# Two-stage gated graph message passing with scatter-add and normalised node updates

A Trainium2 kernel in raw Bass, and a series of changes to it. Each change is traced through the code, then its result is given.

The kernel runs two stages over `NBLOCK` = 49 blocks of `BE` = 512 edges, each block cut into four tiles of 128. GpSimd gathers node rows by indirect DMA and adds each block's message sums into `agg0` and `agg1` in DRAM, while the sync queue loads chunks, keys and features. TensorE sums edges with equal keys through the matrix `same`; stage one builds it by comparison on the vector engine, and stage two from dot products of sign rows (`key_dots`) that `same1_copy` turns into 0 or 1 on the scalar engine. The PSUM pair `ps_k`, two banks each, is shared by `ps_c`, `ps_l`, `ps_dots` and the `k` matmuls of stage two. Every order between engines is a hand-written semaphore count.

## The inputs

The reference program's inputs, by name, type and shape:

~~~text
x: float32 [100000, 48]
src: int32 [25000]
dst: int32 [25000]
edge_attr_40: float32 [25000, 40]
edge_type_8: int32 [25000]
edge_weight: float32 [25000]
edge_weight1: float32 [25000, 1]
node_type_119: int32 [100000]
node_vec: float32 [100000]
L0_gnn_W1: float32 [48, 40]
L0_gnn_b1: float32 [48]
L0_gnn_W2: float32 [48, 48]
L0_gnn_b2: float32 [48]
L0_gnn_emb: float32 [119, 32]
L0_gnn_adaptW: float32 [32, 32]
L0_gnn_gamma: float32 [48]
L0_gnn_beta: float32 [48]
L1_gnn_weight1: float32 [8, 48, 48]
L1_gnn_weight2: float32 [8, 48, 48]
L1_gnn_bias1: float32 [48]
L1_gnn_bias2: float32 [48]
~~~

## The kernel

This version passes the check below. Parts that the changes do not touch are left out, as marked.

~~~python
from contextlib import ExitStack
import concourse.bass as bass
from concourse import mybir
import numpy as np
F32 = mybir.dt.float32
I32 = mybir.dt.int32
BF16 = mybir.dt.bfloat16
ALU = mybir.AluOpType
ACT = mybir.ActivationFunctionType
AX_X = mybir.AxisListType.X
P = 128
N = 100000
E = 25000
H = 48
RAD = 40
NREL = 8
NTYPE = 119
GEMB = 32
CUTOFF = 6.0
EPS = 1e-5
TILES = 4
BE = TILES * P
NBLOCK = -(-E // BE)
COLS = NBLOCK * TILES
NR = 16
NP = NBLOCK * P * NR
NT = NP + TILES * P
NULL = N
assert NULL < NP
TW = H + 2
AW = H + 1
XW = 2 * AW
G = TILES + NR
LO = 2 * P
NHI = NP // LO
assert NHI * LO == NP
CW1 = NREL * H
KC = CW1 // P
OFF = -1.0e30
HALF = 64
PC = NR * H
HR = NR // 2
KEPT = PC + 2 * G
AHEAD = 34
ARRIVE = 8
LAG = 18
LAG1 = 4
AHEAD1 = 6
FIRST = 4
BEHIND = 2
STEPS = 14
PRERUN = FIRST + 2 * STEPS
T2S = 3
SKEW = 4
ROUNDS = NBLOCK + SKEW
assert SKEW % 2 == 0 and SKEW > T2S
FILLS = 14
RUN = 788
assert NT * XW % (FILLS * RUN) == 0
SLOTS = 4
RES = 38
POOL_SET = 16
CONSTS = 13
GROUP = 4
NBITS = 32
assert GROUP * NBITS == P
GROUPS = -(-NBLOCK // GROUP)
APART = -2.0 * NBITS
def place(t):
    return sum(P * (u + 1) for u in range(t))
WIN = place(TILES)
def build(nc, table, both, xt_in_dram, xn_in_dram, types, edge_src, edge_dst, src_rows, dst_rows, edge_feat, dist, norm, rel,
          w1t, b1, w2b, embt, adaptt, gamma, beta, rw1, rb1, rw2, rb2, out):
    agg0 = nc.dram_tensor("agg0", [2 * NT, AW], F32).ap()
    agg1 = nc.dram_tensor("agg1", [NT, H], F32).ap()
    kept = nc.dram_tensor("kept", [NBLOCK, P, KEPT], F32).ap()
    x_mid = nc.dram_tensor("x_mid", [NBLOCK, P, PC], F32).ap()
    low = nc.dram_tensor("low", [NBLOCK, BE], BF16).ap()
# ... lines 79 to 84 left out
    with ExitStack() as ctx:
        def sb(name, shape, dt=F32):
            return ctx.enter_context(nc.sbuf_tensor(name, shape, dt))
        def sem(name):
            return ctx.enter_context(nc.semaphore(name))
        def ring_of(make, n, name, *args):
            return [make(f"{name}_{s}", *args) for s in range(n)]
        def pair_of(make, name, *args):
            return ring_of(make, 2, name, *args)
# ... lines 94 to 152 left out
        with ExitStack() as stage_one:
            def sb1(name, shape, dt=F32):
                return stage_one.enter_context(nc.sbuf_tensor(name, shape, dt))
# ... lines 156 to 209 left out
        def x_rows(b):
            if b < NBLOCK - RES:
                return x2[b % 2][:, :, :]
            at = (NBLOCK - 1 - b) * NR
            return x_res[:, at:at + G, :]
# ... lines 215 to 224 left out
        def psum(name, shape):
            return ctx.enter_context(nc.psum_tensor(name, shape, F32))
# ... lines 227 to 230 left out
        ps_flat = ps_qs[:, :, :].rearrange("p a n -> p (a n)")
        v = ps_flat[:, 0:G * H].rearrange("p (r h) -> p r h", h=H)
        ktot = ps_flat[:, G * H:G * H + G]
        yrstd = ps_flat[:, G * H + G:G * H + 2 * G]
        ps_sums1 = ps_m[:, BE // 2:BE // 2 + TILES * H]
        ps_k = pair_of(psum, "ps_k", [P, 2, 512])
        ps_c = ps_k[0]
        ps_l = [ps_k[1][:, a, 0:NHI] for a in range(2)]
        ps_h1 = ps_m[0:H, :]
        ps_dots = [ps_k[1][:, 0, 0:P], ps_k[1][:, 0, P:3 * P], ps_k[1][:, 1, 0:3 * P], ps_k[1][:, 0, 0:BE]]
        ps_gate = ps_s[:, BE // 2:BE // 2 + TILES * H]
        keys_in = pair_of(sem, "keys_in")
        nodes_in = ring_of(sem, ARRIVE, "nodes_in")
        rows_in = pair_of(sem, "rows_in")
        feat_in = pair_of(sem, "feat_in")
        lows_in = pair_of(sem, "lows_in")
        xt_in = pair_of(sem, "xt_in")
        xn_in = pair_of(sem, "xn_in")
        kept_stored = pair_of(sem, "kept_stored")
# ... lines 250 to 268 left out
        S = {n: sem(n) for n in names}
        def need(eng, semaphore, value):
            if value > 0:
                eng.wait_ge(semaphore, value)
        def uses(b, slots):
            return b // slots + 1
        def rows_of(i):
            return slice(0 if i < NBLOCK else TILES, G if i >= SKEW else TILES)
        def chunk_uses(i):
            return len(range(i, SKEW - 1, -T2S))
        blk = ctx.enter_context(nc.Block())
        @blk.sync
        def _(sp):
            def bc(a, n):
                return a.rearrange("(o n) -> o n", o=1).to_broadcast([P, n])
            def load_feat(b):
                need(sp, S["h1_done"], b - 1)
                sp.dma_start(feat[b % 2][:, :], edge_feat[b]).then_inc(feat_in[b % 2], 16)
            def load_rows(b):
                need(sp, S["same_done"], b - 1)
                sp.dma_start(rows[b % 2][:, :], src_rows[b:b + 1, :].to_broadcast([P, BE])).then_inc(rows_in[b % 2], 16)
            def load_lows(b):
                need(sp, S["low_hot_done"], b - 1)
                sp.dma_start(lows[b % 2][:, :], low[b:b + 1, :].to_broadcast([P, BE])).then_inc(lows_in[b % 2], 16)
            def load_xt(c):
                need(sp, S["c_done"], c - 1)
                need(sp, S["dc_done"], c - 1)
                sp.dma_start(xt[c % 2][0:2 * H, 0:HR // 2 * P], xt_in_dram[c]).then_inc(xt_in[c % 2], 16)
                sp.dma_start(xn[c % 2][:, :], xn_in_dram[c]).then_inc(xn_in[c % 2], 16)
# ... lines 298 to 353 left out
            def load_wide(i):
                s = i % T2S
                if i - T2S >= SKEW:
                    sp.wait_ge(S["x2_done"], i - T2S + 1)
                sp.dma_start(t2[s][:, TILES:G, :].rearrange("p r w -> p (r w)"), wide_chunks[i - SKEW]).then_inc(chunk_in[s], 16)
            def load_kept(i):
                s = i % T2S
                sp.wait_ge(S["x2_done"], i - T2S + 1)
                sp.dma_start(kept_in[s][:, TILES * H:TILES * H + KEPT], kept[i - SKEW]).then_inc(kept_got[s], 16)
            def load_keys(k):
                need(sp, S["signs_done"], k - 1)
                for q in range(GROUP):
                    b = min(k * GROUP + q, NBLOCK - 1)
                    sp.dma_start(rows[k % 2][q * NBITS:(q + 1) * NBITS, :],
                                 dst_rows[b:b + 1, :].to_broadcast([NBITS, BE])).then_inc(keys_in[k % 2], 16)
# ... lines 369 to 385 left out
            def load_mid(b):
                if b < NBLOCK - RES:
                    sp.dma_start(x_last[b % SLOTS][:, :], x_mid[b]).then_inc(last_in[b % SLOTS], 16)
# ... lines 389 to 400 left out
        def _(pool):
            def room(b):
                need(pool, S["hdst_done"], b - AHEAD + 1)
                need(pool, S["weight_done"], b - AHEAD + 1)
            def gather(b):
                room(b)
                for t in range(TILES):
                    gather_tile(b, t)
            def gather_tile(b, t):
                s = b % AHEAD
                c = b * TILES + t
                if t == 0:
                    need(pool, nodes_in[b % ARRIVE], 16 * TILES * (b // ARRIVE))
                pool.indirect_dma_start(nodes[s][:, t, :], None, table,
                                        bass.IndirectOffsetOnAxis(ap=dst_all[:, c:c + 1], axis=0)).then_inc(nodes_in[b % ARRIVE], 16)
# ... lines 416 to 418 left out
            nc.gpsimd.iota(iota_lo[:, :], pattern=[[P, 2]], base=0, channel_multiplier=1,
                           allow_small_or_imprecise_dtypes=True).then_inc(S["pool_set"], 1)
            nc.gpsimd.iota(bit_of[:, :], pattern=[[0, 1]], base=0, channel_multiplier=1).then_inc(S["pool_set"], 1)
            pool.wait_ge(S["idx_in"], 32)
            gather(0)
            nc.gpsimd.iota(iota_hi[:, :], pattern=[[1, NHI]], base=0, channel_multiplier=0,
                           allow_small_or_imprecise_dtypes=True).then_inc(S["pool_set"], 1)
            nc.gpsimd.iota(iota_type[:, :], pattern=[[1, NTYPE]], base=0, channel_multiplier=0,
                           allow_small_or_imprecise_dtypes=True).then_inc(S["pool_set"], 1)
            nc.gpsimd.iota(iota_rel[:, :], pattern=[[1, NREL]], base=0, channel_multiplier=0,
                           allow_small_or_imprecise_dtypes=True).then_inc(S["pool_set"], 1)
            nc.gpsimd.iota(turn0_all[:, :], pattern=[[0, NBLOCK], [2 * P, TILES]], base=2 * NP + 1, channel_multiplier=2,
                           allow_small_or_imprecise_dtypes=True).then_inc(S["pool_set"], 1)
            nc.gpsimd.iota(turn1_all[:, :], pattern=[[0, NBLOCK], [P, TILES]], base=NP, channel_multiplier=1,
                           allow_small_or_imprecise_dtypes=True).then_inc(S["pool_set"], 1)
            nc.gpsimd.memset(gate_in[0][:, :], 1.0).then_inc(S["pool_set"], 1)
            nc.gpsimd.memset(gate_in[1][:, :], 1.0).then_inc(S["pool_set"], 1)
# ... lines 436 to 450 left out
            def add0(b, t):
                c = b * TILES + t
                if t == 0:
                    need(pool, S["added0"], 16 * c)
                pool.indirect_dma_start(agg0, bass.IndirectOffsetOnAxis(ap=once[b % LAG][:, t:t + 1], axis=0),
                                        sums[b % LAG][:, t, :], None, compute_op=ALU.add).then_inc(S["added0"], 16)
            for b in range(1, FIRST):
                gather(b)
# ... lines 459 to 475 left out
            def gather_wide(b, t):
                c = b * TILES + t
                if t == 0:
                    need(pool, S["x2_done"], b - T2S + 1)
                pool.indirect_dma_start(t2[b % T2S][:, t, :], None, wide,
                                        bass.IndirectOffsetOnAxis(ap=src_all[:, c:c + 1], axis=0)).then_inc(ends_in[b % T2S], 16)
            def add1(b, t):
                c = b * TILES + t
                if t == 0:
                    pool.wait_ge(S["once1_done"], b + 1)
                    pool.wait_ge(S["sums1_copied"], b + 1)
                    need(pool, S["added1"], 16 * c)
                pool.indirect_dma_start(agg1, bass.IndirectOffsetOnAxis(ap=once1[b % LAG1][:, t:t + 1], axis=0),
                                        sums1[b % LAG1][:, t, :], None, compute_op=ALU.add).then_inc(S["added1"], 16)
            for b in range(AHEAD1):
                for t in range(TILES):
# ... lines 492 to 500 left out
        @blk.tensor
        def _(pe):
            mm = nc.tensor.matmul
            pe.wait_ge(S["consts_in"], 16 * CONSTS)
            mm(ps_t[0:GEMB, 0:NTYPE], adaptt_sb[:, :], embt_sb[:, :], start=True, stop=True).then_inc(S["pe_set"], 1)
            pe.wait_ge(S["vec_set"], 1)
            mm(ps_q[0:NTYPE, 0:NTYPE], ada[:, :], embt_sb[:, :], start=True, stop=True).then_inc(S["pe_set"], 1)
            pe.wait_ge(S["pool_set"], POOL_SET + 6)
            pe.wait_ge(S["vec_set"], 4)
            def centred(c):
                need(pe, xt_in[c % 2], 16 * uses(c, 2))
                need(pe, S["rl_done"], c)
                need(pe, S["sqd_done"], c)
                for q in range(HR // 2):
                    last = mm(ps_c[:, 0, q * 2 * H:(q + 1) * 2 * H], xt[c % 2][0:2 * H, q * P:(q + 1) * P], centre[:, :],
                              start=True, stop=True)
                last.then_inc(S["c_done"], 1)
            def lookup(b, t):
                if t == 0:
                    pe.wait_ge(S["low_hot_done"], b + 1)
                need(pe, S["zsel_done"], b * TILES + t - 1)
                mm(ps_l[t % 2], low_hot[:, 0, t * P:(t + 1) * P], types_lo[:, 0, :], start=True, stop=False)
                mm(ps_l[t % 2], low_hot[:, 1, t * P:(t + 1) * P], types_lo[:, 1, :], start=False,
                   stop=True).then_inc(S["low_done"], 1)
            def h1(b):
                pe.wait_ge(feat_in[b % 2], 16 * uses(b, 2))
                need(pe, S["gate_in_done"], b)
                mm(ps_h1, w1t_sb[:, :], feat[b % 2][:, :], start=True, stop=True).then_inc(S["h1_done"], 1)
            def sums_within(ps, width, kept_same, m):
                for t in range(TILES):
                    for v in range(t, TILES):
                        at = place(v) + t * P
                        last = mm(ps[:, t * width:(t + 1) * width], kept_same[:, at:at + P], m[:, v, :],
                                  start=(v == t), stop=(v == TILES - 1))
                return last
            def sums0(b):
                pe.wait_ge(S["msg_done"], b + 1)
                pe.wait_ge(S["weight_done"], b + 1)
                pe.wait_ge(S["same_done"], b + 1)
                need(pe, S["sums_copied"], b)
                pe.wait_ge(S["glog_done"], b + 1)
                sums_within(ps_s, AW, same[b % 2], msg[b % 2]).then_inc(S["sums_done"], 1)
            h1(0)
            for t in range(TILES):
                lookup(0, t)
            centred(0)
            for b in range(NBLOCK):
                if b + 1 < NBLOCK:
                    lookup(b + 1, 0)
                    lookup(b + 1, 1)
                pe.wait_ge(S["onehot_done"], b + 1)
                need(pe, S["onehot_t_done"], b)
                for t in range(TILES):
                    last = nc.tensor.transpose(ps_t[0:NTYPE, t * P:(t + 1) * P], onehot[:, t, :], ident[:, :])
                last.then_inc(S["turned_t_done"], 1)
                if b > 0:
                    sums0(b - 1)
                pe.wait_ge(S["onehot_t_done"], b + 1)
                need(pe, S["logit_done"], b)
                for t in range(TILES):
                    last = mm(ps_q[:, t * NTYPE:(t + 1) * NTYPE], onehot_t[:, t * P:(t + 1) * P], q_sb[:, :], start=True, stop=True)
                last.then_inc(S["q_done"], 1)
                if b + 1 < NBLOCK:
                    lookup(b + 1, 2)
                    lookup(b + 1, 3)
                pe.wait_ge(S["gate_in_done"], b + 1)
                need(pe, S["sums_copied"], b)
                for t in range(TILES):
                    last = mm(ps_gate[:, t * H:(t + 1) * H], gate_in[b % 2][0:H + 1, t * P:(t + 1) * P], w2b_sb[0:H + 1, :],
                              start=True, stop=True)
                last.then_inc(S["gate_done"], 1)
                if b + 1 < NBLOCK:
                    h1(b + 1)
                    centred(b + 1)
            sums0(NBLOCK - 1)
            pe.wait_ge(S["rw1_in"], 3 * 16)
            pe.wait_ge(S["rb1_in"], 2 * 16 * NREL)
            def key_dots(b, t):
                at = slice(b % GROUP * NBITS, (b % GROUP + 1) * NBITS)
                bits = signs[b // GROUP % 2]
                mm(ps_dots[t], bits[at, t * P:(t + 1) * P], bits[at, 0:(t + 1) * P], start=True, stop=False)
                mm(ps_dots[t][:, t * P:(t + 1) * P], ident_bf[:, :], later[:, :], start=False, stop=True).then_inc(S["dots_done"], 1)
            for b in range(2, NBLOCK + 3):
                e, f = b - 2, b - 3
# ... lines 585 to 596 left out
                    for t in range(TILES // 2):
                        last = nc.tensor.transpose(ps_t[:, BE // 2 + t * P:BE // 2 + (t + 1) * P], msg1_t[:, t * P:(t + 1) * P], ident[:, :])
                    last.then_inc(S["m1t_done"], 1)
                if e < NBLOCK:
                    pe.wait_ge(S["h2t_copied"], e + 1)
                    for k in range(KC):
                        if k == 0:
                            need(pe, S["relu2_done"], e)
                        if k == 1:
                            need(pe, S["same1_done"], TILES * e)
                        if k == 2:
                            pe.wait_ge(S["relu0_done"], e + 1)
                        for h in range(2):
                            last = mm(ps_k[k % 2][:, h, 0:BE // 2], rw1_sb[HALF * h:HALF * h + H + NREL, k * P:(k + 1) * P],
                                      h2_t[HALF * h:HALF * h + H + NREL, :], start=True, stop=True)
                        last.then_inc(S[f"k{k}_done"], 1)
                if f >= 0:
                    pe.wait_ge(S["same1_done"], TILES * (f + 1))
                    pe.wait_ge(S["msg1_done"], f + 1)
                    need(pe, S["sums1_copied"], f)
                    pe.wait_ge(S["m1_copied"], f + 1)
                    sums_within(ps_sums1, H, same[f % 2], msg1).then_inc(S["sums1_done"], 1)
                if e < NBLOCK:
                    pe.wait_ge(S["signs_done"], e // GROUP + 1)
                    pe.wait_ge(S["relu1_done"], e + 1)
                    for t in range(TILES - 1):
                        key_dots(e, t)
                    need(pe, S["m1_copied"], e)
                    for k in range(KC):
                        pe.wait_ge(S[f"relu{k}_done"], e + 1)
                        for h in range(2):
                            last = mm(ps_m[HALF * h:HALF * (h + 1), 0:BE // 2], rw2_sb[:, k, :], hid1[:, k, h, :],
                                      start=(k == 0), stop=(k == KC - 1))
                    last.then_inc(S["m1_done"], 1)
                    pe.wait_ge(S["same1_done"], TILES * e + 2)
                    key_dots(e, TILES - 1)
        @blk.scalar
        def _(act):
            A = nc.scalar.activation
            act.wait_ge(S["pool_set"], POOL_SET)
            act.wait_ge(S["vec_set"], 5)
            A(cw_b[:, :], cw_a[:, :], ACT.Sin, bias=half_pi[:, :], scale=-float(np.pi) / CUTOFF).then_inc(S["act_set"], 1)
            act.wait_ge(S["consts_in"], 16 * CONSTS)
            def hidden(c):
                s = c % 2
                act.wait_ge(S["c_done"], c + 1)
                need(act, S["pc_done"], c - 1)
                need(act, S["var_d_done"], c - 1)
                A(sqd[s][:, 0:HR, :].rearrange("p r f -> p (r f)"), ps_c[:, 0, 0:HR * H], ACT.Square)
                A(rl[s][:, 0:HR, :].rearrange("p r f -> p (r f)"), ps_c[:, 0, 0:HR * H], ACT.Relu)
                act.wait_ge(S["dc_done"], c + 1)
                A(sqd[s][:, HR:NR, :], dc[:, :, :], ACT.Square).then_inc(S["sqd_done"], 1)
                A(rl[s][:, HR:NR, :], dc[:, :, :], ACT.Relu).then_inc(S["rl_done"], 1)
            def gate_hidden(b):
                act.wait_ge(S["h1_done"], b + 1)
                need(act, S["gate_done"], b - 1)
                A(gate_in[b % 2][0:H, :], ps_h1, ACT.Silu, bias=b1_sb[0:H, :], scale=1.0).then_inc(S["gate_in_done"], 1)
            def sums0_copy(b):
                act.wait_ge(S["sums_done"], b + 1)
                need(act, S["added0"], 16 * TILES * (b - LAG + 1))
                nc.scalar.copy(sums[b % LAG][:, :, :].rearrange("p t w -> p (t w)"), ps_s[:, 0:TILES * AW]).then_inc(S["sums_copied"], 1)
            gate_hidden(0)
            hidden(0)
            for b in range(NBLOCK):
                act.wait_ge(nodes_in[b % ARRIVE], 16 * TILES * uses(b, ARRIVE))
                need(act, S["sums_done"], b - 1)
                nc.scalar.copy(msg[b % 2][:, :, H:AW], nodes[b % AHEAD][:, :, H:H + 1]).then_inc(S["weight_done"], 1)
                act.wait_ge(S["ec_done"], b + 1)
                need(act, S["var_e_done"], b)
# ... lines 666 to 678 left out
            sums0_copy(NBLOCK - 1)
            def same1_copy(b, t):
                act.wait_ge(S["dots_done"], b * TILES + max(t + 1, 2))
                if t == 0:
                    need(act, S["sums1_done"], b - 1)
                    need(act, S["turned1_done"], b)
                n = P * (t + 1)
                A(same[b % 2][:, place(t):place(t) + n], ps_dots[t], ACT.Relu, bias=1.0 - NBITS,
                  accum_out=ahead1[:, t:t + 1]).then_inc(S["same1_done"], 1)
            for b in range(-1, ROUNDS):
                a, e, f = b + 1, b - 1, b - 2
# ... lines 690 to 709 left out
                if 0 <= f < NBLOCK:
                    act.wait_ge(S["k0_done"], f + 1)
                    need(act, S["m1_done"], f)
                    A(hid1[:, 0, :, :], ps_k[0][:, :, 0:BE // 2], ACT.Relu).then_inc(S["relu0_done"], 1)
                if 0 <= e < NBLOCK:
                    act.wait_ge(S["cen_done"], e + 1)
                    need(act, S["evar_done"], e)
                    A(sq[:, :, :], cen[:, :, :], ACT.Square).then_inc(S["sq_done"], 1)
                if 0 <= f < NBLOCK:
                    act.wait_ge(S["k1_done"], f + 1)
                    A(hid1[:, 1, :, :], ps_k[1][:, :, 0:BE // 2], ACT.Relu).then_inc(S["relu1_done"], 1)
                    act.wait_ge(S["k2_done"], f + 1)
                    A(hid1[:, 2, :, :], ps_k[0][:, :, 0:BE // 2], ACT.Relu).then_inc(S["relu2_done"], 1)
                if 0 <= b:
                    act.wait_ge(S["y_done"], b + 1)
                    need(act, S["yssq_done"], b)
                    A(ysq[:, r, :], y[:, r, :], ACT.Square).then_inc(S["ysq_done"], 1)
                if 0 <= f < NBLOCK:
                    same1_copy(f, 0)
                    same1_copy(f, 1)
                if a < NBLOCK:
                    act.wait_ge(S["avar_done"], a + 1)
                    need(act, kept_got[a % T2S], 16 * chunk_uses(a))
                    var_at = TILES * H + PC + G
                    A(kept_in[a % T2S][:, var_at - G:var_at - G + TILES], kept_in[a % T2S][:, var_at:var_at + TILES], ACT.Sqrt, bias=eps[:, :],
                      scale=1.0 / H).then_inc(S["astd_done"], 1)
                if 0 <= e < NBLOCK:
                    act.wait_ge(S["evar_done"], e + 1)
                    need(act, S["erstd_done"], e)
# ... lines 739 to 741 left out
                    need(act, S["yrstd_done"], b)
                    A(ystd[:, r], yvar[:, r], ACT.Sqrt, bias=eps_sq[:, :], scale=1.0 / H).then_inc(S["ystd_done"], 1)
                if 0 <= e < NBLOCK:
                    act.wait_ge(S["erstd_done"], e + 1)
                    need(act, S["h2t_done"], e)
                    for t in range(TILES):
                        last = A(h2[:, t, 0:H], cen[:, t, :], ACT.Relu, scale=erstd[:, t:t + 1])
                    last.then_inc(S["h2_done"], 1)
                if 0 <= f < NBLOCK:
                    same1_copy(f, 2)
                    act.wait_ge(S["m1_done"], f + 1)
                if 0 <= g < NBLOCK:
                    act.wait_ge(S["sums1_done"], g + 1)
                    need(act, S["added1"], 16 * TILES * (g - LAG1 + 1))
                    nc.scalar.copy(sums1[g % LAG1][:, :, :].rearrange("p t w -> p (t w)"), ps_sums1).then_inc(S["sums1_copied"], 1)
                if 0 <= f < NBLOCK:
                    need(act, S["m1t_done"], f)
                    nc.scalar.copy(msg1_t[:, :], ps_m[:, 0:BE // 2]).then_inc(S["m1_copied"], 1)
                    same1_copy(f, 3)
            for b in range(NBLOCK):
                s = b % SLOTS
                act.wait_ge(S["out_done"], b + 1)
                act.dma_start(out_chunks[b], out_sb[s][:, :]).then_inc(out_stored[s], 16)
        @blk.vector
        def _(dve):
            V = nc.vector
            def cols(a, n):
                return a.unsqueeze(2).to_broadcast([P, a.shape[1], n])
            def each(a, n):
                return a.unsqueeze(1).to_broadcast([P, n, a.shape[1]])
            dve.wait_ge(S["src_in_done"], 16)
            V.tensor_scalar(low_int[:, :], src_in[:, :], LO - 1, None, ALU.bitwise_and).then_inc(S["low_set"], 1)
            dve.wait_ge(S["low_set"], 1)
            V.tensor_copy(low_sb[:, :], low_int[:, :]).then_inc(S["low_set"], 1)
            dve.wait_ge(S["types_in_done"], 16)
            V.tensor_copy(types_lo[:, :, :].rearrange("p k n -> p (k n)"), types_in[:, :])
            dve.wait_ge(S["idx_in"], 32)
            V.tensor_scalar(hi_int[:, :], src_all[:, :], 8, None, ALU.logical_shift_right).then_inc(S["keys_set"], 1)
            V.tensor_scalar(key_all[:, :], src_all[:, :], 2.0, 1.0, ALU.mult, ALU.add).then_inc(S["keys_set"], 1)
            dve.wait_ge(S["keys_set"], 2)
            V.tensor_copy(hi_all[:, :], hi_int[:, :]).then_inc(S["keys_set"], 1)
            dve.wait_ge(S["pool_set"], POOL_SET)
            V.tensor_tensor(turn0_all[:, :], turn0_all[:, :], key_all[:, :], ALU.subtract).then_inc(S["keys_set"], 1)
            V.tensor_tensor(turn1_all[:, :], turn1_all[:, :], dst_all[:, :], ALU.subtract).then_inc(S["keys_set"], 1)
            dve.wait_ge(S["consts_in"], 16 * CONSTS)
            dve.wait_ge(S["pe_set"], 1)
            V.tensor_copy(ada[:, :], ps_t[0:GEMB, 0:NTYPE]).then_inc(S["vec_set"], 1)
            dve.wait_ge(S["pe_set"], 2)
            V.tensor_copy(q_sb[:, :], ps_q[0:NTYPE, 0:NTYPE]).then_inc(S["vec_set"], 1)
            V.tensor_copy(bias_rows[:, :, :], each(rb2_b[:, :], NR)).then_inc(S["vec_set"], 1)
            dve.wait_ge(S["pool_set"], POOL_SET + 4)
            V.tensor_copy(ident_bf[:, :], ident[:, :])
            V.tensor_scalar(bit_of[:, :], bit_of[:, :], NBITS - 1, None, ALU.bitwise_and)
            V.tensor_scalar(later[:, :], upto[:, BE - P:BE], -APART, APART, ALU.mult, ALU.add)
            V.tensor_tensor(centre[:, :], centre[:, :], ident[0:2 * H, 0:2 * H], ALU.add).then_inc(S["vec_set"], 1)
            V.tensor_scalar(cw_all[:, :], dist_sb[:, :], -1.0, CUTOFF, ALU.mult, ALU.min).then_inc(S["act_set"], 1)
            V.tensor_scalar(cw_b[:, :], dist_sb[:, :], CUTOFF, None, ALU.min).then_inc(S["act_set"], 1)
            dve.wait_ge(S["act_set"], 2)
            V.tensor_tensor(cw_a[:, :], cw_all[:, :], cw_b[:, :], ALU.max).then_inc(S["vec_set"], 1)
            def low_masks(b):
                dve.wait_ge(lows_in[b % 2], 16 * uses(b, 2))
                need(dve, S["low_done"], b * TILES)
                for k in range(2):
                    last = V.tensor_scalar(low_hot[:, k, :], lows[b % 2][:, :], iota_lo[:, k:k + 1], None, ALU.is_equal)
                last.then_inc(S["low_hot_done"], 1)
            def type_of(b, t):
                c = b * TILES + t
                dve.wait_ge(S["low_done"], c + 1)
                V.scalar_tensor_tensor(out=junk_l[:, t * NHI:(t + 1) * NHI], in0=iota_hi[:, :], scalar=hi_all[:, c:c + 1], in1=ps_l[t % 2],
                                       op0=ALU.is_equal, op1=ALU.mult, accum_out=zs_all[:, c:c + 1]).then_inc(S["zsel_done"], 1)
            dve.wait_ge(S["keys_set"], 5)
            low_masks(0)
            for t in range(TILES):
                type_of(0, t)
            dve.wait_ge(S["act_set"], 3)
            V.tensor_scalar(cw_a[:, :], cw_b[:, :], 1.0, 0.5, ALU.add, ALU.mult).then_inc(S["act_set"], 1)
            dve.wait_ge(S["act_set"], 4)
            V.scalar_tensor_tensor(out=cw_all[:, :], in0=dist_sb[:, :], scalar=CUTOFF, in1=cw_a[:, :],
                                   op0=ALU.is_lt, op1=ALU.mult).then_inc(S["act_set"], 1)
            dve.wait_ge(S["act_set"], 5)
            dve.wait_ge(S["pool_set"], POOL_SET + 6)
            def same_up_to(b, keys, counts, t0=0, t1=TILES):
                for t in range(t0, t1):
                    n = P * (t + 1)
                    at = place(t)
                    last = V.scalar_tensor_tensor(out=same[b % 2][:, at:at + n], in0=rows[b % 2][:, 0:n],
                                                  scalar=keys[:, b * TILES + t:b * TILES + t + 1], in1=upto[:, BE - n:BE],
                                                  op0=ALU.is_equal, op1=ALU.mult, accum_out=counts[:, t:t + 1])
                return last
            def dense_sum(c):
                dve.wait_ge(xn_in[c % 2], 16 * uses(c, 2))
                V.tensor_reduce(dsum[:, :], xn[c % 2][:, :].rearrange("p (r f) -> p r f", f=H), AX_X, ALU.add).then_inc(S["dsum_done"], 1)
            def dense_centre(c):
                dve.wait_ge(S["dsum_done"], c + 1)
                need(dve, S["rl_done"], c)
                need(dve, S["sqd_done"], c)
                V.scalar_tensor_tensor(out=dc[:, :, :], in0=cols(dsum[:, :], H), scalar=-1.0 / H,
                                       in1=xn[c % 2][:, :].rearrange("p (r f) -> p r f", f=H), op0=ALU.mult, op1=ALU.add).then_inc(S["dc_done"], 1)
            dense_sum(0)
            dense_centre(0)
            for b in range(NBLOCK):
# ... lines 843 to 870 left out
                V.scalar_tensor_tensor(out=turned[:, :], in0=ahead[:, :], scalar=1.0, in1=turn0_all[:, at:at + TILES], op0=ALU.is_gt,
                                       op1=ALU.mult).then_inc(S["turned_done"], 1)
                V.tensor_tensor(coef[:, :], node[:, :, H:H + 1].rearrange("p t o -> p (t o)"), cw_all[:, at:at + TILES],
                                ALU.mult).then_inc(S["coef_done"], 1)
                dve.wait_ge(S["rl_done"], b + 1)
                V.tensor_reduce(rsum[:, :], rl[s][:, :, :], AX_X, ALU.add).then_inc(S["rsum_done"], 1)
# ... lines 877 to 884 left out
                V.scalar_tensor_tensor(out=kept_out[s][:, 0:PC].rearrange("p (r f) -> p r f", r=NR), in0=cols(rsum[:, :], H),
                                       scalar=-1.0 / H, in1=rl[s][:, :, :], op0=ALU.mult, op1=ALU.add).then_inc(S["pc_done"], 1)
                dve.wait_ge(S["std_done"], b + 1)
                V.reciprocal(rstd[:, :], kept_out[s][:, PC:PC + TILES]).then_inc(S["rstd_done"], 1)
# ... lines 889 to 897 left out
                dve.wait_ge(S["coef_done"], b + 1)
                V.tensor_tensor(coef_r[:, :], coef[:, :], rstd[:, :], ALU.mult).then_inc(S["coef_r_done"], 1)
                if b + 1 < NBLOCK:
                    type_of(b + 1, 2)
# ... lines 902 to 906 left out
                V.scalar_tensor_tensor(out=hdst[:, :, :], in0=ec[:, :, :], scalar=0.0, in1=cols(coef_r[:, :], H), op0=ALU.max,
                                       op1=ALU.mult).then_inc(S["hdst_done"], 1)
                dve.wait_ge(S["hdst_done"], b + 1)
                dve.wait_ge(S["glog_done"], b + 1)
                V.tensor_tensor(raw[:, :, :], glog[:, :, :], hdst[:, :, :], ALU.mult).then_inc(S["raw_done"], 1)
                dve.wait_ge(S["raw_done"], b + 1)
                V.tensor_reduce(msum[:, :], raw[:, :, :], AX_X, ALU.add).then_inc(S["msum_done"], 1)
# ... lines 914 to 918 left out
            ST, ES = S2 + PC, S2 + PC + G
            for b in range(-1, ROUNDS):
# ... lines 921 to 931 left out
                if yes:
                    if dense:
                        dve.wait_ge(chunk_in[b % T2S], 16 * chunk_uses(b))
                    V.tensor_scalar(tot[:, r], on[:, r, XW - 1:XW].rearrange("p r o -> p (r o)"), 1e-8, None, ALU.max).then_inc(S["tot_done"], 1)
                if a < NBLOCK:
                    dve.wait_ge(ends_in[a % T2S], 16 * TILES * uses(a, T2S))
# ... lines 938 to 944 left out
                if yes:
# ... lines 946 to 948 left out
                    if edges:
                        dve.wait_ge(S["astd_done"], b + 1)
                    V.tensor_tensor(ktot[:, r], rtot[:, r], kin[:, ST:ST + G][:, r], ALU.mult).then_inc(S["ktot_done"], 1)
                if a < NBLOCK:
                    dve.wait_ge(S["asum_done"], a + 1)
                    need(dve, S["arl_done"], a)
                    V.scalar_tensor_tensor(out=ac[:, :, :], in0=cols(asum[:, :], H), scalar=-1.0 / H, in1=on_a[:, 0:TILES, 0:H],
                                           op0=ALU.mult, op1=ALU.add).then_inc(S["ac_done"], 1)
                if yes:
                    dve.wait_ge(S["ktot_done"], b + 1)
                    need(dve, S["x2_done"], b)
                    V.tensor_tensor(v[:, r, :], on[:, r, AW:AW + H], cols(ktot[:, r], H), ALU.mult).then_inc(S["u_done"], 1)
                if 0 <= e < NBLOCK:
                    dve.wait_ge(S["stat_done"], e + 1)
# ... lines 963 to 968 left out
                                    ALU.is_equal).then_inc(S["rel_done"], 1)
                if yes:
                    dve.wait_ge(S["u_done"], b + 1)
                    if edges:
                        dve.wait_ge(S["apc_done"], b + 1)
                    need(dve, S["ysq_done"], b)
                    V.tensor_tensor(y[:, r, :], v[:, r, :], kin[:, 0:S2 + PC].rearrange("p (r f) -> p r f", f=H)[:, r, :], ALU.add).then_inc(S["y_done"], 1)
                if 0 <= b < NBLOCK + GROUP - 1 and b % GROUP == 1:
                    dve.wait_ge(S["bits_done"], b // GROUP + 1)
                    V.tensor_scalar(signs[b // GROUP % 2], rows[b // GROUP % 2][:, :], 2.0, -1.0, ALU.mult,
                                    ALU.add).then_inc(S["signs_done"], 1)
                if a < NBLOCK:
                    dve.wait_ge(S["asq_done"], a + 1)
                    need(dve, kept_got[a % T2S], 16 * chunk_uses(a))
                    V.tensor_reduce(kin_a[:, ES:ES + TILES], asq[:, :, :], AX_X, ALU.add).then_inc(S["avar_done"], 1)
                    dve.wait_ge(S["arl_done"], a + 1)
                    V.tensor_reduce(arsum[:, :], arl[:, :, :], AX_X, ALU.add).then_inc(S["arsum_done"], 1)
                if 0 <= e < NBLOCK:
                    dve.wait_ge(S["sq_done"], e + 1)
# ... lines 988 to 992 left out
                if 0 <= d < NBLOCK:
                    dve.wait_ge(S["same1_done"], TILES * (d + 1))
                    V.scalar_tensor_tensor(out=turned1[:, :], in0=ahead1[:, :], scalar=1.0, in1=turn1_all[:, d * TILES:(d + 1) * TILES],
                                           op0=ALU.is_gt, op1=ALU.mult).then_inc(S["turned1_done"], 1)
                if 0 <= b < NBLOCK and b % GROUP == 0:
                    k = b // GROUP
                    dve.wait_ge(keys_in[k % 2], 16 * GROUP * uses(k, 2))
                    need(dve, S["dots_done"], GROUP * TILES * (k - 1))
                    V.tensor_scalar(rows[k % 2][:, :], rows[k % 2][:, :], bit_of[:, :], 1, ALU.logical_shift_right,
                                    ALU.bitwise_and).then_inc(S["bits_done"], 1)
                if yes:
                    dve.wait_ge(S["yssq_done"], b + 1)
# ... lines 1005 to 1009 left out
                if a < NBLOCK:
                    dve.wait_ge(S["arsum_done"], a + 1)
                    V.scalar_tensor_tensor(out=kin_a[:, 0:S2].rearrange("p (t f) -> p t f", f=H), in0=cols(arsum[:, :], H),
                                           scalar=-1.0 / H, in1=arl[:, :, :], op0=ALU.mult, op1=ALU.add).then_inc(S["apc_done"], 1)
                if 0 <= e < NBLOCK:
                    dve.wait_ge(S["estd_done"], e + 1)
# ... lines 1016 to 1020 left out
                if yes:
                    dve.wait_ge(S["ystd_done"], b + 1)
                    V.reciprocal(yrstd[:, r], ystd[:, r]).then_inc(S["yrstd_done"], 1)
                    dve.wait_ge(S["yrstd_done"], b + 1)
                    V.tensor_tensor(v[:, r, :], y[:, r, :], cols(yrstd[:, r], H), ALU.mult).then_inc(S["ynrm_done"], 1)
                    dve.wait_ge(S["ynrm_done"], b + 1)
                    V.tensor_tensor(v[:, r, :], v[:, r, :], each(gamma_b[:, :], n), ALU.mult).then_inc(S["ygam_done"], 1)
                    dve.wait_ge(S["ygam_done"], b + 1)
                    if 0 <= c < NBLOCK - RES:
# ... lines 1030 to 1034 left out
            for b in range(NBLOCK):
                s = b % SLOTS
                stored = (NBLOCK - RES - 1 - s) // SLOTS + 1
                dve.wait_ge(last_in[s], 16 * uses(b, SLOTS) + 16 * min(uses(b, SLOTS), stored))
                mid = x_last[s][:, :].rearrange("p (r h) -> p r h", r=NR) if b < NBLOCK - RES else x_rows(b)[:, TILES:G, :]
                V.tensor_tensor(x_beta[b % 2][:, :, :], mid, each(beta_b[:, :], NR),
# ... lines 1041 to 1046 left out
def kernel(**inputs):
# ... lines 1048 to 1051 left out
    def edges(v, fill=0):
        full = np.full((ep,), fill, v.dtype)
        full[:E] = v.reshape(-1)
        return full.reshape(NBLOCK, TILES, P)
    def columns(v):
        return v.transpose(2, 0, 1).reshape(P, COLS)
# ... lines 1058 to 1098 left out
    for name, v in arrays.items():
        v = np.ascontiguousarray(v)
        given[f"in_{name}"] = v
        aps.append(nc.dram_tensor(f"in_{name}", v.shape, mybir.dt.from_np(v.dtype), kind="ExternalInput").ap())
    out = nc.dram_tensor("out_0", (NP, H), F32, kind="ExternalOutput").ap()
# ... lines 1104 to 1107 left out
~~~

## The check

Each version is built for the chip and then run in the instruction-level simulator with its race detector on. The run must end, and the outputs must be finite and agree with the reference within bounds. A version can fail by a data race (a PSUM bank conflict among them), a semaphore race, a deadlock, NaN or inf, wrong values, a read of memory that it has not written, or a refusal by the build. The simulator fills memory that was never written with NaN and refuses most reads of bytes that still belong to an earlier tile.

## Change 1, to the kernel above

~~~diff
--- before.py
+++ after.py
@@ -237,6 +237,9 @@
         ps_c = ps_k[0]
         ps_l = [ps_k[1][:, a, 0:NHI] for a in range(2)]
         ps_h1 = ps_m[0:H, :]
+        ps_idle = ps_k[0][:, 1, :]
+        ps_idle1 = ps_k[1][:, 1, :]
+        ps_spare = ps_k[1][:, 0, :]
         ps_dots = [ps_k[1][:, 0, 0:P], ps_k[1][:, 0, P:3 * P], ps_k[1][:, 1, 0:3 * P], ps_k[1][:, 0, 0:BE]]
         ps_gate = ps_s[:, BE // 2:BE // 2 + TILES * H]
         keys_in = pair_of(sem, "keys_in")
@@ -507,6 +510,10 @@
             mm(ps_q[0:NTYPE, 0:NTYPE], ada[:, :], embt_sb[:, :], start=True, stop=True).then_inc(S["pe_set"], 1)
             pe.wait_ge(S["pool_set"], POOL_SET + 6)
             pe.wait_ge(S["vec_set"], 4)
+            spin = ident_bf[:, :].unsqueeze(1).to_broadcast([P, TILES, P])
+            def keep_clock(ps, n):
+                for _ in range(n):
+                    mm(ps, ident_bf[:, :], spin, start=True, stop=True)
             def centred(c):
                 need(pe, xt_in[c % 2], 16 * uses(c, 2))
                 need(pe, S["rl_done"], c)
@@ -526,9 +533,11 @@
                 pe.wait_ge(feat_in[b % 2], 16 * uses(b, 2))
                 need(pe, S["gate_in_done"], b)
                 mm(ps_h1, w1t_sb[:, :], feat[b % 2][:, :], start=True, stop=True).then_inc(S["h1_done"], 1)
-            def sums_within(ps, width, kept_same, m):
+            def sums_within(ps, width, kept_same, m, ps_spin):
                 for t in range(TILES):
                     for v in range(t, TILES):
+                        if v == t and t > 0:
+                            keep_clock(ps_spin, 1)
                         at = place(v) + t * P
                         last = mm(ps[:, t * width:(t + 1) * width], kept_same[:, at:at + P], m[:, v, :],
                                   start=(v == t), stop=(v == TILES - 1))
@@ -539,15 +548,17 @@
                 pe.wait_ge(S["same_done"], b + 1)
                 need(pe, S["sums_copied"], b)
                 pe.wait_ge(S["glog_done"], b + 1)
-                sums_within(ps_s, AW, same[b % 2], msg[b % 2]).then_inc(S["sums_done"], 1)
+                sums_within(ps_s, AW, same[b % 2], msg[b % 2], ps_idle).then_inc(S["sums_done"], 1)
             h1(0)
             for t in range(TILES):
                 lookup(0, t)
             centred(0)
             for b in range(NBLOCK):
+                keep_clock(ps_idle, 3)
                 if b + 1 < NBLOCK:
                     lookup(b + 1, 0)
                     lookup(b + 1, 1)
+                keep_clock(ps_idle, 1)
                 pe.wait_ge(S["onehot_done"], b + 1)
                 need(pe, S["onehot_t_done"], b)
                 for t in range(TILES):
@@ -569,9 +580,12 @@
                     last = mm(ps_gate[:, t * H:(t + 1) * H], gate_in[b % 2][0:H + 1, t * P:(t + 1) * P], w2b_sb[0:H + 1, :],
                               start=True, stop=True)
                 last.then_inc(S["gate_done"], 1)
+                keep_clock(ps_idle, 1)
                 if b + 1 < NBLOCK:
                     h1(b + 1)
+                    keep_clock(ps_idle, 1)
                     centred(b + 1)
+                    keep_clock(ps_idle, 1)
             sums0(NBLOCK - 1)
             pe.wait_ge(S["rw1_in"], 3 * 16)
             pe.wait_ge(S["rb1_in"], 2 * 16 * NREL)
@@ -615,7 +629,8 @@
                     pe.wait_ge(S["msg1_done"], f + 1)
                     need(pe, S["sums1_copied"], f)
                     pe.wait_ge(S["m1_copied"], f + 1)
-                    sums_within(ps_sums1, H, same[f % 2], msg1).then_inc(S["sums1_done"], 1)
+                    need(pe, S["relu1_done"], min(e + 1, NBLOCK))
+                    sums_within(ps_sums1, H, same[f % 2], msg1, ps_idle1).then_inc(S["sums1_done"], 1)
                 if e < NBLOCK:
                     pe.wait_ge(S["signs_done"], e // GROUP + 1)
                     pe.wait_ge(S["relu1_done"], e + 1)
@@ -629,6 +644,7 @@
                                       start=(k == 0), stop=(k == KC - 1))
                     last.then_inc(S["m1_done"], 1)
                     pe.wait_ge(S["same1_done"], TILES * e + 2)
+                    keep_clock(ps_spare, 3)
                     key_dots(e, TILES - 1)
         @blk.scalar
         def _(act):
@@ -724,9 +740,6 @@
                     act.wait_ge(S["y_done"], b + 1)
                     need(act, S["yssq_done"], b)
                     A(ysq[:, r, :], y[:, r, :], ACT.Square).then_inc(S["ysq_done"], 1)
-                if 0 <= f < NBLOCK:
-                    same1_copy(f, 0)
-                    same1_copy(f, 1)
                 if a < NBLOCK:
                     act.wait_ge(S["avar_done"], a + 1)
                     need(act, kept_got[a % T2S], 16 * chunk_uses(a))
@@ -748,7 +761,6 @@
                         last = A(h2[:, t, 0:H], cen[:, t, :], ACT.Relu, scale=erstd[:, t:t + 1])
                     last.then_inc(S["h2_done"], 1)
                 if 0 <= f < NBLOCK:
-                    same1_copy(f, 2)
                     act.wait_ge(S["m1_done"], f + 1)
                 if 0 <= g < NBLOCK:
                     act.wait_ge(S["sums1_done"], g + 1)
@@ -757,7 +769,6 @@
                 if 0 <= f < NBLOCK:
                     need(act, S["m1t_done"], f)
                     nc.scalar.copy(msg1_t[:, :], ps_m[:, 0:BE // 2]).then_inc(S["m1_copied"], 1)
-                    same1_copy(f, 3)
             for b in range(NBLOCK):
                 s = b % SLOTS
                 act.wait_ge(S["out_done"], b + 1)
@@ -790,9 +801,6 @@
             V.tensor_copy(q_sb[:, :], ps_q[0:NTYPE, 0:NTYPE]).then_inc(S["vec_set"], 1)
             V.tensor_copy(bias_rows[:, :, :], each(rb2_b[:, :], NR)).then_inc(S["vec_set"], 1)
             dve.wait_ge(S["pool_set"], POOL_SET + 4)
-            V.tensor_copy(ident_bf[:, :], ident[:, :])
-            V.tensor_scalar(bit_of[:, :], bit_of[:, :], NBITS - 1, None, ALU.bitwise_and)
-            V.tensor_scalar(later[:, :], upto[:, BE - P:BE], -APART, APART, ALU.mult, ALU.add)
             V.tensor_tensor(centre[:, :], centre[:, :], ident[0:2 * H, 0:2 * H], ALU.add).then_inc(S["vec_set"], 1)
             V.tensor_scalar(cw_all[:, :], dist_sb[:, :], -1.0, CUTOFF, ALU.mult, ALU.min).then_inc(S["act_set"], 1)
             V.tensor_scalar(cw_b[:, :], dist_sb[:, :], CUTOFF, None, ALU.min).then_inc(S["act_set"], 1)
~~~

The change adds `keep_clock` filler matmuls into PSUM views, with a `relu1_done` wait before stage-two `sums_within`; it deletes every `same1_copy` call and the vector writes of `ident_bf`, `bit_of` and `later`. Two things are to be checked: whether `same1_done` reaches every value that the tensor and vector engines wait for, and whether `ident_bf`, `bit_of` and `later` hold their intended values before each read.

`same1_done` is raised by the activation inside `same1_copy`, and no call of that function is left, so the count stays 0. In stage two the round `e = 0` reaches `pe.wait_ge(S["same1_done"], TILES * e + 2)`, which asks for 2, and the vector engine asks for `TILES * (d + 1)`, 4 at `d = 0`. Neither can pass, which is a deadlock, but one that lies behind all of stage one.

`keep_clock` reads `ident_bf` as the stationary operand and, through `spin`, as the moving one. Its first call is `keep_clock(ps_idle, 3)` at `b = 0` of the first block loop. The wait `pe.wait_ge(S["vec_set"], 4)` in front still passes, because `ada`, `q_sb`, `bias_rows` and `centre` give four increments. The line that filled `ident_bf` is deleted, so this matmul reads bytes never written, long before the hang.

`later` is unwritten too, and `bit_of` keeps 0 to 127 from its iota instead of 0 to 31; the printed lines read both in stage two. `key_dots` also multiplies by `ident_bf`, so a chip would compute with garbage as well.

Verdict: it reads memory that it has not written, or goes out of bounds.

Result: the version read memory that it had not written, or went out of bounds.

~~~text
RuntimeError: Attempt to read data for sbuf tensor ident_bf (id: 7) accessed memory that's uninitialized
~~~

## Change 2, to the kernel above

~~~diff
--- before.py
+++ after.py
@@ -237,6 +237,9 @@
         ps_c = ps_k[0]
         ps_l = [ps_k[1][:, a, 0:NHI] for a in range(2)]
         ps_h1 = ps_m[0:H, :]
+        ps_idle = ps_k[0][:, 1, :]
+        ps_idle1 = ps_k[1][:, 1, :]
+        ps_spare = ps_k[1][:, 0, :]
         ps_dots = [ps_k[1][:, 0, 0:P], ps_k[1][:, 0, P:3 * P], ps_k[1][:, 1, 0:3 * P], ps_k[1][:, 0, 0:BE]]
         ps_gate = ps_s[:, BE // 2:BE // 2 + TILES * H]
         keys_in = pair_of(sem, "keys_in")
@@ -507,6 +510,10 @@
             mm(ps_q[0:NTYPE, 0:NTYPE], ada[:, :], embt_sb[:, :], start=True, stop=True).then_inc(S["pe_set"], 1)
             pe.wait_ge(S["pool_set"], POOL_SET + 6)
             pe.wait_ge(S["vec_set"], 4)
+            spin = ident_bf[:, :].unsqueeze(1).to_broadcast([P, TILES, P])
+            def keep_clock(ps, n):
+                for _ in range(n):
+                    mm(ps, ident_bf[:, :], spin, start=True, stop=True)
             def centred(c):
                 need(pe, xt_in[c % 2], 16 * uses(c, 2))
                 need(pe, S["rl_done"], c)
@@ -526,9 +533,11 @@
                 pe.wait_ge(feat_in[b % 2], 16 * uses(b, 2))
                 need(pe, S["gate_in_done"], b)
                 mm(ps_h1, w1t_sb[:, :], feat[b % 2][:, :], start=True, stop=True).then_inc(S["h1_done"], 1)
-            def sums_within(ps, width, kept_same, m):
+            def sums_within(ps, width, kept_same, m, ps_spin):
                 for t in range(TILES):
                     for v in range(t, TILES):
+                        if v == t and t > 0:
+                            keep_clock(ps_spin, 1)
                         at = place(v) + t * P
                         last = mm(ps[:, t * width:(t + 1) * width], kept_same[:, at:at + P], m[:, v, :],
                                   start=(v == t), stop=(v == TILES - 1))
@@ -539,15 +548,17 @@
                 pe.wait_ge(S["same_done"], b + 1)
                 need(pe, S["sums_copied"], b)
                 pe.wait_ge(S["glog_done"], b + 1)
-                sums_within(ps_s, AW, same[b % 2], msg[b % 2]).then_inc(S["sums_done"], 1)
+                sums_within(ps_s, AW, same[b % 2], msg[b % 2], ps_idle).then_inc(S["sums_done"], 1)
             h1(0)
             for t in range(TILES):
                 lookup(0, t)
             centred(0)
             for b in range(NBLOCK):
+                keep_clock(ps_idle, 3)
                 if b + 1 < NBLOCK:
                     lookup(b + 1, 0)
                     lookup(b + 1, 1)
+                keep_clock(ps_idle, 1)
                 pe.wait_ge(S["onehot_done"], b + 1)
                 need(pe, S["onehot_t_done"], b)
                 for t in range(TILES):
@@ -569,9 +580,12 @@
                     last = mm(ps_gate[:, t * H:(t + 1) * H], gate_in[b % 2][0:H + 1, t * P:(t + 1) * P], w2b_sb[0:H + 1, :],
                               start=True, stop=True)
                 last.then_inc(S["gate_done"], 1)
+                keep_clock(ps_idle, 1)
                 if b + 1 < NBLOCK:
                     h1(b + 1)
+                    keep_clock(ps_idle, 1)
                     centred(b + 1)
+                    keep_clock(ps_idle, 1)
             sums0(NBLOCK - 1)
             pe.wait_ge(S["rw1_in"], 3 * 16)
             pe.wait_ge(S["rb1_in"], 2 * 16 * NREL)
@@ -615,7 +629,8 @@
                     pe.wait_ge(S["msg1_done"], f + 1)
                     need(pe, S["sums1_copied"], f)
                     pe.wait_ge(S["m1_copied"], f + 1)
-                    sums_within(ps_sums1, H, same[f % 2], msg1).then_inc(S["sums1_done"], 1)
+                    need(pe, S["relu1_done"], min(e + 1, NBLOCK))
+                    sums_within(ps_sums1, H, same[f % 2], msg1, ps_idle1).then_inc(S["sums1_done"], 1)
                 if e < NBLOCK:
                     pe.wait_ge(S["signs_done"], e // GROUP + 1)
                     pe.wait_ge(S["relu1_done"], e + 1)
@@ -629,6 +644,7 @@
                                       start=(k == 0), stop=(k == KC - 1))
                     last.then_inc(S["m1_done"], 1)
                     pe.wait_ge(S["same1_done"], TILES * e + 2)
+                    keep_clock(ps_spare, 3)
                     key_dots(e, TILES - 1)
         @blk.scalar
         def _(act):
@@ -724,9 +740,6 @@
                     act.wait_ge(S["y_done"], b + 1)
                     need(act, S["yssq_done"], b)
                     A(ysq[:, r, :], y[:, r, :], ACT.Square).then_inc(S["ysq_done"], 1)
-                if 0 <= f < NBLOCK:
-                    same1_copy(f, 0)
-                    same1_copy(f, 1)
                 if a < NBLOCK:
                     act.wait_ge(S["avar_done"], a + 1)
                     need(act, kept_got[a % T2S], 16 * chunk_uses(a))
@@ -748,6 +761,8 @@
                         last = A(h2[:, t, 0:H], cen[:, t, :], ACT.Relu, scale=erstd[:, t:t + 1])
                     last.then_inc(S["h2_done"], 1)
                 if 0 <= f < NBLOCK:
+                    same1_copy(f, 0)
+                    same1_copy(f, 1)
                     same1_copy(f, 2)
                     act.wait_ge(S["m1_done"], f + 1)
                 if 0 <= g < NBLOCK:
~~~

The change adds `keep_clock` filler matmuls into three PSUM views, adds a `relu1_done` wait before stage-two `sums_within`, and moves the first two `same1_copy` calls behind the `h2` activations. Two things are to be checked: whether `ps_idle`, `ps_idle1` and `ps_spare` hold no value still to be read when overwritten, and whether the `relu1_done` and `same1_done` waits close no cycle with the new scalar-engine order.

`ps_k[0]` and `ps_k[1]` each span two 2 KiB banks. Stage one uses `ps_c[:, 0, ...]` of the first, so `ps_idle` is free there. The stage-two `k` matmuls rewrite it with `start=True`, and the Trainium skill ("TensorE: Matmul & The Clock Gate") has matmuls complete in program order. `ps_idle1` holds half `h = 1` of the `k == 1` product; the new wait asks for its reader, `relu1_done` at `e + 1`. In the last round, `e = 49`, it holds `ps_dots[2]` of block 48, and `TILES * (f + 1)` = 196 covers that copy. `ps_spare` holds `ps_dots[0]` and `ps_dots[1]`; `TILES * e + 2` counts both copies.

`relu1` of block `e` needs `k1_done` at `e + 1`, raised earlier in the same TensorE round; that iteration's scalar wait for `sums1_done` at `g + 1` stands behind it. The `sq` activation in front of `relu1` waits for `cen_done` from the vector engine, whose printed lines wait for no `sums1` count. Copies 0 and 1 need `dots_done` at `4e + 2`, and three dots are issued before TensorE waits for those copies. Waits for multiples of `TILES` count copy 3, which already stood behind `h2`. No circle closes.

Verdict: it passes the check.

Result: the version passed the check.

## Change 3, on top of change 2

~~~diff
--- before.py
+++ after.py
@@ -554,11 +554,9 @@
                 lookup(0, t)
             centred(0)
             for b in range(NBLOCK):
-                keep_clock(ps_idle, 3)
                 if b + 1 < NBLOCK:
                     lookup(b + 1, 0)
                     lookup(b + 1, 1)
-                keep_clock(ps_idle, 1)
                 pe.wait_ge(S["onehot_done"], b + 1)
                 need(pe, S["onehot_t_done"], b)
                 for t in range(TILES):
@@ -580,12 +578,9 @@
                     last = mm(ps_gate[:, t * H:(t + 1) * H], gate_in[b % 2][0:H + 1, t * P:(t + 1) * P], w2b_sb[0:H + 1, :],
                               start=True, stop=True)
                 last.then_inc(S["gate_done"], 1)
-                keep_clock(ps_idle, 1)
                 if b + 1 < NBLOCK:
                     h1(b + 1)
-                    keep_clock(ps_idle, 1)
                     centred(b + 1)
-                    keep_clock(ps_idle, 1)
             sums0(NBLOCK - 1)
             pe.wait_ge(S["rw1_in"], 3 * 16)
             pe.wait_ge(S["rb1_in"], 2 * 16 * NREL)
~~~

The change removes the `keep_clock` calls written directly in the tensor engine's first block loop and keeps those inside `sums_within` and before the last `key_dots`. Two things are to be checked: whether no later instruction relies on what the removed matmuls wrote to `ps_idle`, and whether the semaphore waits of `lookup`, `h1` and `centred` alone order their PSUM writes after the earlier reads.

`ps_idle` is `ps_k[0][:, 1, :]`. Its readers are the stage-two activations on `ps_k[0][:, :, 0:BE // 2]`, which wait for `k0_done` or `k2_done`; those matmuls first write columns 0 to 255 of both halves with `start=True`. In stage one `hidden` reads `ps_c[:, 0, 0:HR * H]`, 384 columns of the other bank. The removed matmuls carried no `then_inc`, so no count changes, and the fillers kept in `sums_within` start their own groups. Nothing relies on the removed values.

`lookup` for tile `c = b * TILES + t` writes `ps_l[t % 2]`, last read by `type_of` for tile `c - 2`; its wait for `zsel_done` at `c - 1` covers tiles 0 to `c - 2`. `h1(b)` waits for `gate_in_done` at `b`, raised by the read of `ps_h1` for block `b - 1`. `centred(c)` waits for `rl_done` at `c`, raised by the fourth activation of `hidden(c - 1)`. Both reads of `ps_c` come before it in ScalarE's queue, a strict FIFO by the Trainium skill ("PSUM — Partial Sum Buffer"). These waits order the writes whatever stands between.

Verdict: it passes the check.

Result: the version passed the check.
